# A change to a kernel

A Trainium2 kernel in raw Bass. Each change is traced through the code before it is run; then its result is given, and at the end why.

## The kernel

This version passes the check below. Parts that the changes do not touch are left out, as marked.

~~~python
from contextlib import ExitStack
import concourse.bass as bass
from concourse import mybir
ALU = mybir.AluOpType
ACT = mybir.ActivationFunctionType
AX = mybir.AxisListType
F32 = mybir.dt.float32
I32 = mybir.dt.int32
P = 128
NODES, DIM = 12500, 256
NB = -(-NODES // P)
CHUNK = 4
NCH = -(-NB // CHUNK)
ROWS = NCH * CHUNK * P
LAST = NB - (NCH - 1) * CHUNK
KC = DIM // P
# ... lines 17 to 20 left out
END = (1 << 30) - (1 << 15)
# ... lines 22 to 28 left out
LOT = 4
HELD = 21
SPAN = 32
EARLY = 20
class Ctx:
    def __init__(self, nc, stage):
        self.nc, self.stage, self.stack, self.sems = nc, stage, ExitStack(), []
    def __enter__(self):
        self.stack.__enter__()
        return self
    def __exit__(self, *e):
        if e[0] is None and self.sems:
            self.nc.all_engine_barrier()
            self.nc.clear_and_free_semaphores(self.sems)
            self.nc.all_engine_barrier()
        return self.stack.__exit__(*e)
    def sb(self, name, shape, dt=F32):
        return self.stack.enter_context(self.nc.sbuf_tensor(f"{self.stage}_{name}", list(shape), dt))
    def ps(self, name, shape, dt=F32):
        return self.stack.enter_context(self.nc.psum_tensor(f"{self.stage}_{name}", list(shape), dt))
    def sem(self, name):
        self.sems.append(self.nc.alloc_semaphore(f"{self.stage}_{name}"))
        return self.sems[-1]
class Link:
    def __init__(self, eng, sem, base=0):
        self.eng, self.sem, self.base, self.n = eng, sem, base, 0
    def on(self, eng):
        self.eng = eng
# ... lines 57 to 62 left out
    K = {
        "ident": c.sb("ident", [P, P]), "ones": c.sb("ones", [P, P]),
        "iota": c.sb("iota", [P, P]), "iotai": c.sb("iotai", [P, P], I32),
        "low": c.sb("low", [P, 1]), "eps": c.sb("eps", [P, 1]), "bneps": c.sb("bneps", [P, 1]),
    }
# ... lines 68 to 91 left out
    edges = full + (rest > 0)
# ... lines 93 to 106 left out
        loaded, numbered, made, stepped, turned, moved = (
            c.sem(n) for n in ("loaded", "numbered", "made", "stepped", "turned", "moved"))
# ... lines 109 to 227 left out
class FirstTables:
    SLOTS, LOT, STORES = 7, 8, 4
    def __init__(self, nc, K, name, xin, ws, table, copies):
        self.nc, self.K, self.name, self.ws, self.copies = nc, K, name, ws, copies
        self.xv, self.tv = (t.rearrange("(b p) d -> p b d", p=P) for t in (xin, table))
        self.N = table.shape[0] // P // 2
        self.pairs = [range(s * self.LOT, min(s * self.LOT + self.LOT, self.N)) for s in range(self.SLOTS)]
        assert self.pairs[-1].stop == self.N and len(self.pairs[-1]) > 0
        self.done = [p.stop for p in self.pairs]
    def place(self, c):
        L, C = self.LOT, self.ws.shape[2]
        self.x = [c.sb(f"x{s}", [P, 2, DIM]) for s in range(2 * L)]
        self.xn = [c.sb(f"xn{s}", [P, 2, DIM]) for s in range(L)]
        self.xT = [c.sb(f"xT{h}", [P, KC, 2, P]) for h in range(2)]
# ... lines 242 to 245 left out
        self.xTp = [c.ps(f"xTp{h}", [P, KC, 2, P]) for h in range(2)]
        self.hp = [c.ps(f"hp{j}", [P, 512]) for j in range(2)]
        self.x_in = [c.sem(f"x_in{s}") for s in range(2 * L)]
        self.stored = [c.sem(f"stored{s}") for s in range(self.STORES)]
# ... lines 250 to 260 left out
    def store(self, pool):
        for n in range(self.N):
            pool.wait_ge(self.h_copied, n + 1)
            pool.dma_start(self.tv[:, 2 * n:2 * n + 2, :], self.rows[n % self.STORES][:, :, :])\
                .then_inc(self.stored[n % self.STORES], 16)
        for s in range(self.STORES):
            pool.wait_ge(self.stored[s], 16 * len(range(s, self.N, self.STORES)))
# ... lines 268 to 361 left out
class RouterOrder:
    SLOTS, LOCAL, SEP, PIECES, BURST = 6, 4, 32, 7, 7
    def __init__(self, nc, K, c, name, words, src, dst, sorted_keys, seps, firsts, start, count):
        self.nc, self.K, self.src, self.dst, self.start, self.count = nc, K, src, dst, start, count
# ... lines 366 to 371 left out
        SEP = self.SEP
# ... lines 373 to 383 left out
        self.below, self.at = c.sb(f"{name}below", [P, NB]), c.sb(f"{name}at", [P, NB])
# ... lines 385 to 433 left out
        for q, bank in enumerate(banks):
# ... lines 435 to 438 left out
    def vector(self, dve, banks):
        nc, K, keys, M = self.nc, self.K, self.keys, self.M
        tt, ts = nc.vector.tensor_tensor, nc.vector.tensor_scalar
        link = Link(dve, self.made)
        stepped, moved, turned = self.stepped, self.moved, self.turned
# ... lines 444 to 535 left out
        below, at, SEP = self.below, self.at, self.SEP
# ... lines 537 to 570 left out
        for a in (0, NB // 2):
            count_below(a, a + NB // 2, SEP, self.near[:, a:a + NB // 2, :])
            if a:
                link(tt(self.ends[:, :], at[:, :], below[:, :], ALU.add))
                dve.sem_inc(self.ended, 1)
            yield
        yield
        yield
        dve.wait_ge(self.start_in, 32)
# ... lines 580 to 593 stand in the diff
        self.src = c.sb("resrc", [P, cols], I32)
        self.rows = c.sb("rerows", [P, cols, X])
        self.first = c.sb("refirst", [P, cols])
        self.tmpn = c.sb("retmpn", [P, NB])
# ... lines 598 to 619 left out
    def keep_nodes(self, act):
        self.nc.scalar.copy(self.nodes, self.made).then_inc(self.moved, 1)
        act.wait_ge(self.moved, 1)
    SPLIT = 22
    def split_keys(self, dve):
        nc, cols, has, first, tmpn = self.nc, self.cols, self.has, self.first, self.tmpn
        dst, dstf, inner, before = self.dst, self.dstf, self.lone, self.run
        link = Link(dve, self.ready)
        ts, tt, copy = nc.vector.tensor_scalar, nc.vector.tensor_tensor, nc.vector.tensor_copy
# ... lines 629 to 656 left out
    LOTS, AHEAD = 8, 4
    def fetch(self, pool, outputs):
        nc, G = self.nc, self.G
# ... lines 660 to 681 left out
    def store(self, sp, g, col, n):
        sp.wait_ge(self.piece_done, g + 1)
        sp.dma_start(self.rsum.rearrange("(p c) w -> p c w", p=P)[:, bass.ds(col, n), :],
                     self.rows[:, bass.ds(col, n), :]).then_inc(self.kept, 16)
# ... lines 686 to 690 left out
        nc, H, W, X = self.nc, self.H, self.W, self.X
# ... lines 692 to 694 left out
        first, inner, low = self.first[:, bass.ds(col, n)], self.inner[:, 0:n], self.low[:, 0:n]
# ... lines 696 to 719 left out
        nc, H, W, D = self.nc, self.H, self.W, self.D
# ... lines 721 to 736 left out
        nc, K, H, W, D, X, NG = self.nc, self.K, self.H, self.W, self.D, self.X, self.NG
        col, n = self.span(NG)
        with Ctx(nc, "rf") as c:
            turned = c.ps("turned", [P, 3, P])
            backp = c.ps("backp", [P, 2, W])
            wide = c.sb("wide", [P, 2, W])
            state = c.sb("state", [P, 3, P])
            high, total = c.sb("high", [P, P + 1]), c.sb("total", [P, P + 1])
            step = c.sb("step", [P, 2, P])
# ... lines 746 to 828 left out
        parts, at = [], 0
# ... lines 830 to 836 left out
        srcf, low, pads, step = (spare(q) for q in range(2, 6))
# ... lines 838 to 842 left out
        before = c.sb("before", [P, 1])
# ... lines 844 to 858 left out
        here, there, after = nodef[:, 1:cols + 1], nodef[:, 0:cols], nodef[:, 2:cols + 2]
# ... lines 860 to 931 left out
                def take(g):
                    f, k = groups[g]
                    dve.wait_ge(turned, g + 1)
                    copy(views[f][:, k:k + 4, :], turnp[g % 4][:, :, :]).then_inc(taken, 1)
# ... lines 936 to 996 left out
def sum_messages(nc, K, name, tiles, H, table, lay, sums, room, beside, landed, begun=0):
    W, R, D, G, T = DIM + H, DIM + 2 * H, DIM // H, H // 4, SPAN
    N = tiles // T
    LOTS, LEAD, BANKS, RING = T // LOT, 3, 4, 4
    HEAD = T // 2
    STEPS = 19
    WC, AC = slice(DIM, DIM + H), slice(DIM, DIM + 2 * H)
    HELD = 4
# ... lines 1005 to 1011 left out
        mark, keep = ([side[a][:, :, q] for a in range(2)] for q in range(2))
# ... lines 1013 to 1018 left out
        fill, fwd, ad, bwd = (c.sb(n, [P, G, P]) for n in ("fill", "fwd", "ad", "bwd"))
# ... lines 1020 to 1022 left out
        heads, cinb = c.sb("heads", [P, G, T]), c.sb("cinb", [P, G, T])
# ... lines 1024 to 1036 left out
        held = [c.sem(f"held{s}") for s in range(HELD)]
# ... lines 1038 to 1391 left out
class Sums:
    def __init__(self, nc, c, sums, lasts, acc):
        self.nc, self.rows, self.lasts, self.acc = nc, sums.rearrange("r (u w) -> (r u) w", u=LOT), lasts, acc
        self.arrived = [c.sem(f"sums_arrived{s}") for s in range(2)]
        self.ready = c.sem("sums_ready")
        self.b, self.n, self.due = 0, 0, [0, 0]
    def fetch(self, pool, blocks):
        s = self.n % 2
        if self.n >= 2:
            pool.wait_ge(self.arrived[s], self.due[s])
        for b in range(self.b, self.b + blocks):
            self.nc.gpsimd.indirect_dma_start(self.acc[:, b % self.acc.shape[1], :], None, self.rows,
                                              bass.IndirectOffsetOnAxis(ap=self.lasts[:, b:b + 1], axis=0))\
                .then_inc(self.arrived[s], 16)
        self.b, self.n, self.due[s] = self.b + blocks, self.n + 1, self.due[s] + 16 * blocks
    def fetch_now(self, pool, blocks):
        self.fetch(pool, blocks)
        s = (self.n - 1) % 2
        pool.wait_ge(self.arrived[s], self.due[s])
        pool.sem_inc(self.ready, 1)
    def landed(self, eng, n, blocks):
        eng.wait_ge(self.arrived[n % 2], 16 * blocks * (n // 2 + 1))
def begin(nc, c, x, xp, arena, fill, layers):
# ... lines 1415 to 1417 left out
    take = extra * DIM // 100
# ... lines 1419 to 1421 left out
    with Ctx(nc, "begin") as s:
        loaded, ch = s.sem("loaded"), s.sem("ch")
        work = []
        for w, att_src, att_dst, ws, at in layers:
            F = w.shape[1]
# ... lines 1427 to 1458 left out
def node_tables(nc, K, name, xin, ws, table, bias):
    N, XS, HS = NB // 2, 4, 4
    assert NB % 2 == 0
    C, TW = ws.shape[2], table.shape[1]
    with Ctx(nc, name) as c:
        x = [c.sb(f"x{s}", [P, 2, DIM]) for s in range(XS)]
        xn = [c.sb(f"xn{h}", [P, 2, DIM]) for h in range(2)]
        xT = [c.sb(f"xT{h}", [P, KC, 2, P]) for h in range(2)]
# ... lines 1467 to 1473 left out
        xTp = [c.ps(f"xTp{h}", [P, KC, 2, P]) for h in range(2)]
        hp = [[c.ps(f"hp{h}{j}", [P, 512]) for j in range(2)] for h in range(2)]
# ... lines 1476 to 1480 left out
        stored = [c.sem(f"stored{s}") for s in range(HS)]
        xv = xin.rearrange("(b p) d -> p b d", p=P)
        tv = table.rearrange("(b p) d -> p b d", p=P)
        with nc.Block() as block:
# ... lines 1485 to 1567 left out
            def _(pe):
# ... lines 1569 to 1575 left out
                def multiply(n):
                    pe.wait_ge(xT_copied, n + 1)
                    if n >= 2:
                        pe.wait_ge(h_copied, n - 1)
# ... lines 1580 to 1583 left out
                    mm.then_inc(h_ready, 1)
# ... lines 1585 to 1589 left out
            @block.gpsimd
            def _(pool):
                for n in range(N):
                    pool.wait_ge(h_copied, n + 1)
# ... lines 1594 to 1605 stand in the diff
        begins = c.sb("begins", [P, NB])
        dest = c.sem("dest")
        RH, edges = fill.shape[1], fill.shape[0]
        par = c.sb("par", [P, DIM])
        ring = lambda n, shape, size=R: [c.sb(f"{n}{s}", shape) for s in range(size)]
        x, t = (ring(n, [P, 2, DIM]) for n in "xt")
        room = arena[:, arena.shape[1] - 4 * R * DIM:].rearrange("p (q s j d) -> p q s j d", q=2, s=R, j=2)
        y, u = ([room[:, q, s, :, :] for s in range(R)] for q in range(2))
        at = arena.shape[1] - 4 * R * DIM - 4 * DIM
        xn = [arena[:, at + s * 2 * DIM:at + (s + 1) * 2 * DIM].rearrange("p (j d) -> p j d", j=2) for s in range(2)]
        xT = ring("xT", [P, KC, 2, P])
        stats, mv, sd, rstd, off = (ring(n, [P, 2, w]) for n, w in (
# ... lines 1618 to 1625 stand in the diff
             "par_in", "inverted", "divided", "counted", "var_ready", "sd_ready", "scaled", "off_ready",
             "normed", "gained", "done", "counted2", "var2_ready", "sd2_ready", "scaled2", "off2_ready", "xn_ready",
             "xT_ready", "xT_copied", "h_ready", "h_copied", "kept", "placed"))
        xT_kept = [c.sem(f"xT_kept{s}") for s in range(R)]
        x_in = [c.sem(f"x_in{s}") for s in range(R)]
        stored = [c.sem(f"stored{s}") for s in range(R)]
        blocks = lambda d: d.rearrange("(b p) d -> p b d", p=P)
        xv, ov, tv = blocks(xin), blocks(xout), blocks(table)
        heads = lambda a: a.rearrange("p b (h d) -> p b h d", h=H)
        gains = par[:, :].unsqueeze(1).to_broadcast([P, 2, DIM])
        with nc.Block() as block:
            @block.sync
            def _(sp):
                def load(n):
                    sp.dma_start(x[n % R][:, :, :], xv[:, 2 * n:2 * n + 2, :]).then_inc(x_in[n % R], 16)
                sp.dma_start(par[:, :], gamma.partition_broadcast(P)).then_inc(par_in, 16)
                for n in range(R):
                    load(n)
                for n in range(R, N + LATE):
# ... lines 1645 to 1661 stand in the diff
                    sums.fetch(pool, 2)
                for n in range(N):
                    if n + AHEAD < N:
                        if n + AHEAD >= KEPT:
                            pool.wait_ge(divided, n + AHEAD - KEPT + 1)
                        sums.fetch(pool, 2)
                    if n == 0:
                        pool.wait_ge(dest, 4)
                    pool.wait_ge(h_copied, n + 1)
# ... lines 1671 to 1677 left out
            def _(act):
                def root(n):
                    act.wait_ge(var_ready, n + 1)
                    nc.scalar.activation(sd[n % R][:, :, :], mv[n % R][:, :, 1:2], ACT.Sqrt,
                                         bias=K["eps"][:, 0:1]).then_inc(sd_ready, 1)
                def norm(n):
                    act.wait_ge(off_ready, n + 1)
                    if n >= R:
                        act.wait_ge(done, n - R + 1)
                    for j in range(2):
                        m = nc.scalar.activation(u[n % R][:, j, :], t[n % R][:, j, :], ACT.Identity,
                                                 bias=off[n % R][:, j, :], scale=rstd[n % R][:, j, :])
                    m.then_inc(normed, 1)
                def store(n):
                    act.wait_ge(done, n + 1)
                    act.dma_start(ov[:, 2 * n:2 * n + 2, :], y[n % R][:, :, :]).then_inc(stored[n % R], 16)
                def root2(n):
                    act.wait_ge(var2_ready, n + 1)
                    nc.scalar.activation(sd2[n % R][:, :, :], mv2[n % R][:, :, 1:2], ACT.Sqrt,
                                         bias=K["eps"][:, 0:1]).then_inc(sd2_ready, 1)
                def norm2(n):
                    act.wait_ge(off2_ready, n + 1)
                    if n >= 2:
                        act.wait_ge(xT_ready, n - 1)
                    for j in range(2):
                        m = nc.scalar.activation(xn[n % 2][:, j, :], y[n % R][:, j, :], ACT.Identity,
                                                 bias=off2[n % R][:, j, :], scale=rstd2[n % R][:, j, :])
# ... lines 1705 to 1732 stand in the diff
                    pe.wait_ge(xT_copied, n + 1)
                    if n >= 2:
# ... lines 1735 to 1748 stand in the diff
                def invert(n):
                    sums.landed(dve, n, 2)
                    nc.vector.reciprocal(rden[:, 2 * n:2 * n + 2, :], held(n)[:, :, DIM:DIM + H])\
                        .then_inc(inverted, 1)
# ... lines 1753 to 1779 left out
                def finish(n):
                    dve.wait_ge(x_in[n % R], 16 * (n // R + 1))
                    if n >= R:
                        dve.wait_ge(stored[n % R], 16 * (n // R))
                        dve.wait_ge(xn_ready, n - R + 1)
                    dve.wait_ge(gained, n + 1)
                    tt(y[n % R][:, :, :], u[n % R][:, :, :], x[n % R][:, :, :], ALU.add).then_inc(done, 1)
                def spread2(n):
                    dve.wait_ge(done, n + 1)
# ... lines 1789 to 1802 left out
                        op0=ALU.mult, op1=ALU.mult).then_inc(off2_ready, 1)
                link = Link(dve, dest)
                link(nc.vector.tensor_scalar(begins[:, :], count[:, :], 0.0, None, ALU.is_gt))
                link(nc.vector.tensor_scalar(begins[:, :], begins[:, :], -float(FAR), float(FAR), ALU.mult, ALU.add))
# ... lines 1807 to 1818 stand in the diff
    link(m)
    dve.sem_inc(passed, 1)
    for j in range(J):
        m = nc.vector.bn_aggr(mv[:, j, :], stats[:, j, :])
    m.then_inc(var_ready, 1)
    dve.wait_ge(sd_ready, count)
# ... lines 1825 to 1828 left out
def mixing_weights(nc, c, name, arena, wr, br, w1, b1, bn1, w2, b2, bn2, wo, bo):
    NE = w1.shape[0]
    size = NE * KC * DIM
    big = [arena[:, q * size:(q + 1) * size] for q in range(3)]
    w = {"wrs": c.sb(f"{name}wrs", [P, KC, NE]), "brs": c.sb(f"{name}brs", [P, NE]), "bos": c.sb(f"{name}bos", [P, NE, DIM]),
         "par": c.sb(f"{name}par", [P, 2, 5, NE * KC]), "w_in": c.sem(f"{name}w_in"), "big_in": [c.sem(f"{name}big_in{q}") for q in range(3)],
         "rest": arena[:, 3 * size:],
         "big": [t.rearrange("p (e k h) -> p e k h", e=NE, k=KC) for t in big]}
    loads = [(w["wrs"][:, :, :], wr.rearrange("(k p) e -> p k e", p=P)), (w["brs"][:, :], br.partition_broadcast(P)),
# ... lines 1838 to 1842 left out
    def issue(sp):
        with nc.allow_non_contiguous_dma("features of a parameter go to the partitions"):
            for o, d in loads:
                sp.dma_start(o, d).then_inc(w["w_in"], 16)
# ... lines 1847 to 1850 left out
def mix_experts(nc, K, name, acc, H, bias, xin, xout, beta, lifted, w, order, sums):
    wrs, brs, bos, w_in = w["wrs"], w["brs"], w["bos"], w["w_in"]
    w1s, w2s, wos = w["big"]
    NE = brs.shape[1]
    par = w["par"][:, :, :, :].rearrange("p l q (e k) -> p l q e k", k=KC)
    NT = CHUNK * P
    YPC = 2 * NE
    LINKS, XLINKS, AHEAD = 6, 6, 2
    at = lambda i, J: slice(i % HELD * CHUNK, i % HELD * CHUNK + J)
    with Ctx(nc, name) as c:
        scale, shift = c.sb("scale", [P, 2, NE, KC]), c.sb("shift", [P, 2, NE, KC])
        x, xn = (c.sb(n, [P, CHUNK, DIM]) for n in ("x", "xn"))
        par_a, rden = c.sb("bias", [P, DIM]), c.sb("rden", [P, CHUNK, H])
        par_b = c.sb("beta", [P, DIM])
        chunks = w["rest"][:, 0:5 * KC * NT].rearrange("p (q k t) -> p q k t", q=5, k=KC)
        xT, h1s, h2s = chunks[:, 0, :, :], [chunks[:, 1 + j, :, :] for j in range(2)], [chunks[:, 3 + j, :, :] for j in range(2)]
        D = DIM // H
# ... lines 1868 to 1872 left out
        yp = [c.ps(f"yp{m}", [P, 2, DIM]) for m in range(2)]
# ... lines 1874 to 1884 left out
        with nc.Block() as block:
# ... lines 1886 to 1903 left out
                def store(i, J=CHUNK):
                    pool.wait_ge(ysum_ready, i + 1)
                    rows = acc[:, at(i, J), 0:DIM]
                    pool.dma_start(ov[:, bass.ds(i * CHUNK, J), :], rows).then_inc(stored, 16)
                    pool.wait_ge(stored, i * 16 + 16)
                    nc.gpsimd.tensor_tensor(rows, rows, par_b[:, :].unsqueeze(1).to_broadcast([P, J, DIM]), ALU.add)\
                        .then_inc(raised, 1)
                    pool.wait_ge(raised, i + 1)
                    pool.dma_start(lv[:, bass.ds(i * CHUNK, J), :], rows).then_inc(lifted_out, 16)
# ... lines 1913 to 1954 left out
                def step(i, J, later):
                    act.wait_ge(scores_ready, i + 1)
                    nc.scalar.activation(wgt[:, 0:J, :], wgt[:, 0:J, :], ACT.Exp).then_inc(exp_ready, 1)
                    for e in range(NE):
                        for l, (pp, hs, ready, done) in enumerate(((h1p, h1s, h1_ready, h1_done),
                                                                   (h2p, h2s, h2_ready, h2_done))):
                            for m in range(KC):
                                act.wait_ge(ready, i * (NE * KC) + e * KC + m + 1)
                                nc.scalar.activation(hs[e % 2][:, m, 0:J * P], pp[m][:, 0:J * P], ACT.Relu,
                                                     bias=shift[:, l, e, m:m + 1], scale=scale[:, l, e, m:m + 1])\
                                  .then_inc(done, 1)
                        if e == 1 and later:
                            root(i + 1, later)
                    if later:
                        copy_xT(i + 1, later)
# ... lines 1970 to 2042 left out
            def _(dve):
# ... lines 2044 to 2071 left out
                def step(i, J, later, looped=False):
# ... lines 2073 to 2086 left out
                    for e in range(NE):
# ... lines 2088 to 2094 left out
                        for q in range(Q):
# ... lines 2096 to 2101 left out
                            m.then_inc(y_used, 1)
# ... lines 2103 to 2106 left out
                    dve.wait_ge(y_used, now(NE))
# ... lines 2108 to 2122 left out
def expert_weights(nc, c, name, arena, w1, b1, w2, b2):
    NE, _, HID = w1.shape
    HC = HID // P
    at, parts = 0, []
# ... lines 2127 to 2129 left out
    w = {"w1s": parts[0].rearrange("p (e k h) -> p e k h", e=NE, k=KC),
         "w2s": parts[1].rearrange("p (e k h) -> p e k h", e=NE, k=HC),
         "b2s": parts[2].rearrange("p (e d) -> p e d", e=NE), "b1s": c.sb(f"{name}b1s", [P, NE * HC]),
         "w_in": c.sem(f"{name}w_in"), "rest": arena[:, at:]}
    loads = [(parts[0].rearrange("p (g h) -> p g h", h=HID), w1.rearrange("e (k p) h -> p (e k) h", p=P)),
             (parts[1].rearrange("p (g h) -> p g h", h=DIM), w2.rearrange("e (k p) h -> p (e k) h", p=P)),
             (parts[2], b2.rearrange("e d -> (e d)").partition_broadcast(P)),
             (w["b1s"][:, :], b1.rearrange("e (k p) -> p (e k)", p=P))]
    w["loads"] = len(loads)
    def issue(sp):
        with nc.allow_non_contiguous_dma("features of a bias go to the partitions"):
# ... lines 2141 to 2147 stand in the diff
    b1s = w["b1s"][:, :].rearrange("p (e k) -> p e k", e=NE)
    hid = w["rest"][:, 0:2 * HC * NT].rearrange("p (q k t) -> p q k t", q=2, k=HC)
    at = 2 * HC * NT + 2 * CHUNK * DIM
# ... lines 2151 to 2156 stand in the diff
        hp = [c.ps(f"hp{m}", [P, NT]) for m in range(HC)]
        yp = [c.ps(f"yp{m}", [P, 2, DIM]) for m in range(2)]
        names = ("h_ready", "h_done", "y_ready", "y_used", "z_ready", "z_free", "stored")
        h_ready, h_done, y_ready, y_used, z_ready, z_free, stored = (c.sem(n) for n in names)
        xT_in = [c.sem(f"xT_in{j}") for j in range(2)]
        zv = z.rearrange("(b p) f -> p b f", p=P)
        with nc.Block() as block:
            @block.sync
            def _(sp):
# ... lines 2166 to 2172 stand in the diff
                def step(i, J, later, g=None):
                    if later:
                        if i > 0:
                            sp.wait_ge(h_ready, i * (NE * HC))
# ... lines 2177 to 2183 stand in the diff
                    if g is not None:
                        edges.store(sp, g, g * G, G)
                G, LAG, NG = edges.G, edges.LAG, edges.NG
                for i in range(LAG):
                    step(i, CHUNK, CHUNK)
                edges.load(sp, 0, 0, G)
# ... lines 2190 to 2202 stand in the diff
                def step(i, J, g=None):
                    for e in range(NE):
                        for m in range(HC):
                            act.wait_ge(h_ready, i * (NE * HC) + e * HC + m + 1)
                            nc.scalar.activation(hs[e % 2][:, m, 0:J * P], hp[m][:, 0:J * P], ACT.Gelu,
                                                 bias=b1s[:, e, m:m + 1])\
                              .then_inc(h_done, 1)
                        if e == 2 and g is not None:
                            edges.weigh(act, g, edges.G)
                edges.keep_nodes(act)
                act.wait_ge(w_in, 16 * w["loads"])
                for i in range(edges.LAG):
# ... lines 2215 to 2221 stand in the diff
                    pe.wait_ge(xT_in[i % 2], 16 * (CHUNK // 2) * (i // 2) + 16 * (J // 2))
                def hidden(i, e, J):
                    for m in range(HC):
                        pe.wait_ge(h_done, i * (NE * HC) + e * HC + m + 1)
                        for k in range(KC):
                            mm = nc.tensor.matmul(hp[m][:, 0:J * P], w1s[:, e, k, m * P:(m + 1) * P], xT[i % 2][:, k, 0:J * P],
                                                  start=(k == 0), stop=(k == KC - 1))
                        mm.then_inc(h_ready, 1)
                def step(i, J, later):
                    Q = J // 2
                    for e in range(NE):
                        if e + 1 < NE:
                            hidden(i, e + 1, J)
                        elif later:
                            arrived(i + 1, later)
                            hidden(i + 1, 0, later)
                        pe.wait_ge(h_done, i * (NE * HC) + (e + 2) * HC)
                        for j in range(J):
                            if j % 2 == 0:
                                pe.wait_ge(y_used, i * (2 * NE) + Q * e + j // 2 + (1 if Q == 2 or e == 0 else 2))
                            for k in range(HC):
                                mm = nc.tensor.matmul(yp[j // 2][:, j % 2, :], hs[e % 2][:, k, j * P:(j + 1) * P],
                                                      w2s[:, e, k, :], start=(k == 0), stop=(k == HC - 1))
                            if j % 2:
                                mm.then_inc(y_ready, 1)
# ... lines 2247 to 2256 stand in the diff
                dve.sem_inc(y_used, 2)
                dve.sem_inc(z_free, 2)
                dve.wait_ge(w_in, 16 * w["loads"])
                def step(i, J, g=None, pair=None, half=0):
                    Q = J // 2
                    for e in range(NE):
                        dve.wait_ge(z_free, i * NE + e + 1)
                        for q in range(Q):
                            dve.wait_ge(y_ready, i * (2 * NE) + Q * e + q + 1)
                            nc.vector.tensor_tensor(zs[e % 2][:, 2 * q:2 * q + 2, :], yp[q][:, :, :],
                                                    b2s[:, e, :].unsqueeze(1).to_broadcast([P, 2, DIM]), ALU.add)\
                              .then_inc(y_used, 1)
                        dve.wait_ge(y_used, i * (2 * NE) + Q * (e + 1) + 2)
                        dve.sem_inc(z_ready, 1)
                        if e == 1 and g is not None:
                            edges.highs(dve, g, g * G, G, (edges.rows_in[half], pair * (16 * G) + 16 * G))
                        if e == 3 and g is not None:
                            edges.sums(dve, g, g * G, G)
                G, LAG, NG = edges.G, edges.LAG, edges.NG
                assert NE == 4
                edges.split_keys(dve)
                for i in range(LAG):
                    step(i, CHUNK)
# ... lines 2280 to 2287 stand in the diff
    N, XS, YS, DS, LATE = NB // 2, 12, 4, 2, 2
    REST = NODES - (NB - 1) * P
    assert NB % 2 == 0 and REST > 0 and all(a % 2 == 0 for a, _ in PARTS)
    with Ctx(nc, name) as c:
        sums = c.sb("sums", [P, NB, X])
# ... lines 2293 to 2301 left out
        held = arena.shape[1] // (2 * NE * DIM)
        zs = [arena[:, s * 2 * NE * DIM:(s + 1) * 2 * NE * DIM].rearrange("p (j f) -> p j f", j=2)
# ... lines 2304 to 2315 left out
        stored = [c.sem(f"stored{s}") for s in range(YS)]
        xv, zv = xin.rearrange("(b p) d -> p b d", p=P), z.rearrange("(b p) f -> p b f", p=P)
        ov = out[0:(NB - 2) * P, :].rearrange("(b p) d -> p b d", p=P)
        with nc.Block() as block:
            @block.sync
            def _(sp):
                for q, a in enumerate((bias, gamma, beta)):
                    sp.dma_start(par[:, q, :], a.partition_broadcast(P)).then_inc(par_in, 16)
                for n in range(N):
                    s = n % XS
                    if n >= XS:
                        sp.wait_ge(begun, n - XS + 1)
# ... lines 2328 to 2362 left out
                def store(n):
                    s = n % YS
                    act.wait_ge(done, n + 1)
                    if n < N - 1:
                        act.dma_start(ov[:, 2 * n:2 * n + 2, :], y[s][:, :, :]).then_inc(stored[s], 16)
                    else:
                        act.dma_start(out[(NB - 2) * P:(NB - 1) * P, :], y[s][:, 0, :]).then_inc(stored[s], 16)
                        act.dma_start(out[(NB - 1) * P:NODES, :], y[s][0:REST, 1, :]).then_inc(stored[s], 16)
# ... lines 2371 to 2482 left out
def gnn_two_layers(nc, a, out):
    def dram(name, shape, dt=F32):
        return nc.dram_tensor(name, shape, dt).ap()
    with Ctx(nc, "k") as c:
        K = make_constants(nc, c)
        xs = [dram(f"x{j}", (ROWS, DIM)) for j in range(4)]
        heads = [a[f"L{q}_gnn_att_src"].shape[0] for q in range(2)]
        H, NE = a["L1_ffn_att_src"].shape
        F = H * NE
        arena = c.sb("arena", [P, 2 * SPAN * (DIM + 2 * max(heads))])[:, :]
        sizes = [KC * (DIM + 2 * n) for n in heads]
        room = c.sb("ws", [P, sum(sizes)])[:, :]
        wide = [room[:, sum(sizes[:q]):sum(sizes[:q + 1])].rearrange("p (k f) -> p k f", k=KC) for q in range(2)]
        wide.append(c.sb("wsr", [P, KC, F + 2 * H])[:, :, :])
        fill = dram("rfill", (a["L1_ffn_edge_index"].shape[1], H))
# ... lines 2498 to 2507 left out
        experts, load_experts = expert_weights(nc, c, "f1", arena, a[f + "W1"], a[f + "b1"], a[f + "W2"], a[f + "b2"])
# ... lines 2509 to 2513 left out
        rstart, rcount = c.sb("rstart", [P, NB]), c.sb("rcount", [P, NB])
# ... lines 2515 to 2523 left out
        lasts = c.sb("lasts", [P, NB], I32)[:, :]
        sums = [dram(f"sums{q}", (tiles // LOT * P, LOT * (DIM + heads[q]))) for q in range(2)]
        htab = [dram(f"htab{q}", (NB * P, DIM + 2 * heads[q])) for q in range(2)]
        with Ctx(nc, "g0") as g:
# ... lines 2528 to 2531 left out
            acc = g.sb("acc", [P, HELD * CHUNK, DIM + heads[0]])
# ... lines 2533 to 2542 left out
        C = F + 2 * H
        table = dram("rtab", (NB * P, C))
        turned = dram("turned", (NB // 2, P, KC * 2 * P))
        made = arena[:, NE * a["L1_ffn_W1"].shape[2] * (KC + DIM // P) + NE * DIM:][:, 0:NB * C]\
            .rearrange("p (b w) -> p b w", w=C)
        with Ctx(nc, "g1") as g:
            node_tables(nc, K, "g1nt", xs[2], wide[1], htab[1], a["L1_gnn_bias"])
            acc = g.sb("acc", [P, HELD * CHUNK, DIM + heads[1]])
# ... lines 2551 to 2561 stand in the diff
            rsum = dram("rsum", (RE, C))
# ... lines 2563 to 2569 stand in the diff
_INS = ['x', 'src', 'dst', 'L0_gnn_W', 'L0_gnn_att_src', 'L0_gnn_att_dst', 'L0_gnn_bias', 'L0_ffn_Wr', 'L0_ffn_br',
        'L0_ffn_W1', 'L0_ffn_b1', 'L0_ffn_g1', 'L0_ffn_be1', 'L0_ffn_m1', 'L0_ffn_v1', 'L0_ffn_W2', 'L0_ffn_b2',
        'L0_ffn_g2', 'L0_ffn_be2', 'L0_ffn_m2', 'L0_ffn_v2', 'L0_ffn_Wo', 'L0_ffn_bo', 'L1_gnn_W', 'L1_gnn_att_src',
        'L1_gnn_att_dst', 'L1_gnn_bias', 'L1_gnn_gamma', 'L1_gnn_beta', 'L1_ffn_W_gat', 'L1_ffn_att_src',
        'L1_ffn_att_dst', 'L1_ffn_b_gat', 'L1_ffn_ln_gamma', 'L1_ffn_ln_beta', 'L1_ffn_W1', 'L1_ffn_b1', 'L1_ffn_W2',
        'L1_ffn_b2', 'L1_ffn_edge_index']
def kernel(**inputs):
# ... lines 2577 to 2582 left out
    for name in _INS:
        a = _np.ascontiguousarray(inputs[name])
        arrays[f"in_{name}_dram"] = a
        args[name] = nc.dram_tensor(f"in_{name}_dram", a.shape, _mybir.dt.from_np(a.dtype),
                                    kind="ExternalInput").ap()
# ... lines 2588 to 2591 left out
~~~

## The check

Each version is built for the chip and then run in the instruction-level simulator with its race detector on. The run must end, and the outputs must be finite and agree with the reference within bounds. A version can fail by a data race, a semaphore race, a deadlock, NaN or inf, wrong values, a read of memory that it has not written, or a refusal by the build. The simulator fills memory that was never written with NaN and refuses most reads of bytes that still belong to an earlier tile. The race detector takes semaphore waits and drains, with what follows from them, as order. Queue order serves between TensorE's matmuls and transposes, except in the row-tile case below; on another engine it does not order a compute instruction's write after an earlier compute instruction's read, whatever the distance. It also counts as data races, when nothing orders them, two engines on one PSUM bank and 32-partition quadrant, reads included; two matmuls from different row tiles of one tiling mode into one bank and quadrant; and two Pool instructions in which different Q7 cores both read or both write the same 16 partitions, the cores being counted from each operand's start partition. A wait on an engine's compute instruction covers its earlier compute instructions. Most reads of SBUF or PSUM bytes last written under another tensor's name are refused, padding included.

## Change 1, to the kernel above

~~~diff
--- before.py
+++ after.py
@@ -580,14 +580,14 @@
         link(tt(self.count[:, :], self.ends[:, :], self.start[:, :], ALU.subtract))
         yield
 class EdgeSums:
-    G, LAG = 46, 3
+    G, LAG = 50, 4
     def __init__(self, nc, K, c, cols, H, F, table, sorted_keys, start, count, nodes, made, fill, rsum, endi, has):
         self.nc, self.K, self.cols, self.H, self.table = nc, K, cols, H, table
         self.nodes, self.made = nodes, made
         self.fill, self.rsum, self.sorted_keys, self.start, self.count = fill, rsum, sorted_keys, start, count
         self.W, self.D, self.X = H + F, F // H, 2 * H + F
         self.endi, self.has = endi, has
-        self.NG = NCH - self.LAG
+        self.NG = NCH - FirstExperts.COUNT - self.LAG
         self.REST = cols - self.NG * self.G
         assert self.REST > 0 and self.NG % 2 == 0
         X, most = self.X, max(self.G, self.REST)
@@ -1594,12 +1594,80 @@
                     pool.dma_start(tv[:, 2 * n:2 * n + 2, :], rows[n % HS][:, :, 0:TW]).then_inc(stored[n % HS], 16)
                 for s in range(HS):
                     pool.wait_ge(stored[s], 16 * len(range(s, N, HS)))
-def finish_and_route(nc, K, name, acc, H, xin, xout, gamma, ws, table, keep, arena, sums, start, count, fill, starti, turned):
+class FirstExperts:
+    COUNT, BEGIN, PACE = 1, 8, 1
+    def __init__(self, nc, K, w, z, room):
+        self.nc, self.K, self.w, self.z = nc, K, w, z
+        self.NE, self.HC, self.NT = w["w1s"].shape[1], w["w2s"].shape[2], CHUNK * P
+        at, parts = 0, []
+        for n in (2 * self.HC * self.NT, 2 * CHUNK * DIM, KC * self.COUNT * self.NT):
+            parts.append(room[:, at:at + n])
+            at += n
+        self.hs = parts[0].rearrange("p (q k t) -> p q k t", q=2, k=self.HC)
+        self.zs = parts[1].rearrange("p (q j d) -> p q j d", q=2, j=CHUNK)
+        self.xT = parts[2].rearrange("p (k t) -> p k t", k=KC)
+        self.b1s = w["b1s"][:, :].rearrange("p (e k) -> p e k", e=self.NE)
+        self.zv = z.rearrange("(b p) f -> p b f", p=P)
+        done = [("hidden", 0, q) for q in range(self.HC)]
+        for t in range(self.COUNT * self.NE):
+            if t + 1 < self.COUNT * self.NE:
+                done += [("hidden", t + 1, q) for q in range(self.HC)]
+            done += [("output", t, q) for q in range(CHUNK)]
+        self.units = done
+        self.END = self.BEGIN + -(-len(done) // self.PACE)
+    def allocate(self, c):
+        self.hp = [c.ps(f"ehp{m}", [P, self.NT]) for m in range(self.HC)]
+        self.yp = [c.ps(f"eyp{m}", [P, 2, DIM]) for m in range(2)]
+        self.h_ready, self.h_done, self.y_ready, self.y_used, self.z_ready = (c.sem("e" + n) for n in (
+            "h_ready", "h_done", "y_ready", "y_used", "z_ready"))
+        self.stored = [c.sem(f"estored{q}") for q in range(2)]
+    def at(self, n):
+        a = (n - self.BEGIN) * self.PACE
+        return self.units[max(a, 0):max(a + self.PACE, 0)]
+    def wait_weights(self, eng):
+        eng.wait_ge(self.w["w_in"], 16 * self.w["loads"])
+    def hidden(self, pe, t, m):
+        i, e = divmod(t, self.NE)
+        if t > 0:
+            pe.wait_ge(self.h_done, (t - 1) * self.HC + m + 1)
+        for k in range(KC):
+            mm = self.nc.tensor.matmul(self.hp[m][:, :], self.w["w1s"][:, e, k, m * P:(m + 1) * P],
+                                       self.xT[:, k, i * self.NT:(i + 1) * self.NT], start=(k == 0), stop=(k == KC - 1))
+        mm.then_inc(self.h_ready, 1)
+    def output(self, pe, t, j):
+        e = t % self.NE
+        pe.wait_ge(self.h_done, (t + 1) * self.HC)
+        if j % 2 == 0 and t > 0:
+            pe.wait_ge(self.y_used, (t - 1) * 2 + j // 2 + 1)
+        for k in range(self.HC):
+            mm = self.nc.tensor.matmul(self.yp[j // 2][:, j % 2, :], self.hs[:, t % 2, k, j * P:(j + 1) * P],
+                                       self.w["w2s"][:, e, k, :], start=(k == 0), stop=(k == self.HC - 1))
+        if j % 2:
+            mm.then_inc(self.y_ready, 1)
+    def curve(self, act, t, m):
+        act.wait_ge(self.h_ready, t * self.HC + m + 1)
+        self.nc.scalar.activation(self.hs[:, t % 2, m, :], self.hp[m][:, :], ACT.Gelu,
+                                  bias=self.b1s[:, t % self.NE, m:m + 1]).then_inc(self.h_done, 1)
+    def take(self, dve, t, q):
+        if q == 0 and t >= 2:
+            dve.wait_ge(self.stored[t % 2], 16 * (t // 2))
+        dve.wait_ge(self.y_ready, t * 2 + q + 1)
+        self.nc.vector.tensor_tensor(self.zs[:, t % 2, 2 * q:2 * q + 2, :], self.yp[q][:, :, :],
+                                     self.w["b2s"][:, t % self.NE, :].unsqueeze(1).to_broadcast([P, 2, DIM]), ALU.add)\
+            .then_inc(self.y_used, 1)
+    def store(self, sp, t):
+        i, e = divmod(t, self.NE)
+        sp.wait_ge(self.y_used, t * 2 + 2)
+        sp.dma_start(self.zv[:, i * CHUNK:(i + 1) * CHUNK, e * DIM:(e + 1) * DIM], self.zs[:, t % 2, :, :])\
+          .then_inc(self.stored[t % 2], 16)
+def finish_and_route(nc, K, name, acc, H, xin, xout, gamma, ws, table, keep, arena, sums, start, count, fill, starti, turned, first):
     D = DIM // H
-    N, R, AHEAD, LATE, TURNED = NB // 2, 4, 24, 8, 7
+    N, R, AHEAD, LATE, TURNED, FOLLOW = NB // 2, 4, 24, 8, 7, 8
+    assert first.END + FOLLOW < N
     C, TW = ws.shape[2], table.shape[1]
     assert NB % 2 == 0 and TW == C
-    KEPT = HELD * CHUNK // 2
+    KEPT = acc.shape[1] // 2
+    assert AHEAD <= KEPT
     held = lambda n: acc[:, n % KEPT * 2:n % KEPT * 2 + 2, :]
     with Ctx(nc, name) as c:
         rden = c.sb("rden", [P, NB, H])
@@ -1618,8 +1686,12 @@
             ("stats", 6), ("mv", 2), ("sd", 1), ("rstd", 1), ("off", 1)))
         stats2, mv2, sd2, rstd2, off2 = (ring(n, [P, 2, w]) for n, w in (
             ("stats2", 6), ("mv2", 2), ("sd2", 1), ("rstd2", 1), ("off2", 1)))
-        xTp = [c.ps(f"xTp{h}", [P, KC, 2, P]) for h in range(2)]
-        hp = [c.ps(f"hp{h}", [P, 2, C]) for h in range(2)]
+        xTp = c.ps("xTp", [P, KC, 2, P])
+        both_hp = c.ps("hp", [P, 2, 2, 2 * C])
+        hp = [both_hp[:, h, :, 0:C] for h in range(2)]
+        first.allocate(c)
+        rows_of = lambda n, k, j: xT[n % R][:, k, j, :] if n >= 2 * first.COUNT else \
+            first.xT[:, k, (2 * n + j) * P:(2 * n + j + 1) * P]
         (par_in, inverted, divided, counted, var_ready, sd_ready, scaled, off_ready, normed, gained, done,
          counted2, var2_ready, sd2_ready, scaled2, off2_ready, xn_ready, xT_ready, xT_copied, h_ready, h_copied,
          kept, placed) = (c.sem(n) for n in (
@@ -1645,17 +1717,22 @@
                     if n < N:
                         sp.wait_ge(done, n - R + 1)
                         load(n)
-                    if 0 <= n - TURNED < N:
+                    if 2 * first.COUNT <= n - TURNED < N:
                         m = n - TURNED
                         sp.wait_ge(xT_copied, m + 1)
                         sp.dma_start(turned[m], xT[m % R][:, :, :, :].rearrange("p k j t -> p (k j t)"))\
                           .then_inc(xT_kept[m % R], 16)
+                    for kind, o, q in first.at(n - FOLLOW - 1):
+                        if kind == "output" and q == CHUNK - 1:
+                            first.store(sp, o)
                     if n >= LATE:
                         m = n - LATE
                         sp.wait_ge(h_copied, m + 1)
                         sp.dma_start(tv[:, 2 * m:2 * m + 2, :], keep[:, 2 * m:2 * m + 2, :]).then_inc(kept, 16)
                 for s in range(R):
-                    sp.wait_ge(xT_kept[s], 16 * len(range(s, N, R)))
+                    sp.wait_ge(xT_kept[s], 16 * len([n for n in range(s, N, R) if n >= 2 * first.COUNT]))
+                for q in range(2):
+                    sp.wait_ge(first.stored[q], 16 * (first.COUNT * first.NE // 2))
             @block.gpsimd
             def _(pool):
                 for n in range(AHEAD):
@@ -1705,28 +1782,37 @@
                     m.then_inc(xn_ready, 1)
                 def copy_xT(n):
                     act.wait_ge(xT_ready, n + 1)
-                    if n >= R:
+                    if n < 2 * first.COUNT:
+                        nc.scalar.copy(first.xT[:, :, 2 * n * P:(2 * n + 2) * P],
+                                       xTp[:, :, :, :].rearrange("p k j t -> p k (j t)")).then_inc(xT_copied, 1)
+                        return
+                    if n - R >= 2 * first.COUNT:
                         act.wait_ge(h_ready, n - R + 1)
-                        act.wait_ge(xT_kept[n % R], 16 * (n // R))
-                    nc.scalar.copy(xT[n % R][:, :, :, :], xTp[n % 2][:, :, :, :]).then_inc(xT_copied, 1)
+                        act.wait_ge(xT_kept[n % R], 16 * len(range(n - R, 2 * first.COUNT - 1, -R)))
+                    nc.scalar.copy(xT[n % R][:, :, :, :], xTp[:, :, :, :]).then_inc(xT_copied, 1)
                 def copy_h(n):
                     act.wait_ge(h_ready, n + 1)
-                    nc.scalar.copy(keep[:, 2 * n:2 * n + 2, :], hp[n % 2][:, :, :]).then_inc(h_copied, 1)
+                    nc.scalar.copy(keep[:, 2 * n:2 * n + 2, :], hp[n % 2]).then_inc(h_copied, 1)
+                first.wait_weights(act)
                 for n in range(1, N + 8):
                     for step, lag in ((root, 1), (norm, 2), (store, 3), (root2, 4), (norm2, 5), (copy_xT, 6), (copy_h, 7)):
                         if 0 <= n - lag < N:
                             step(n - lag)
+                    for kind, o, m in first.at(n - FOLLOW + 1):
+                        if kind == "hidden" and m == first.HC - 1:
+                            for m in range(first.HC):
+                                first.curve(act, o, m)
                 for s in range(R):
                     act.wait_ge(stored[s], 16 * len(range(s, N, R)))
             @block.tensor
             def _(pe):
                 def turn(n):
                     pe.wait_ge(xn_ready, n + 1)
-                    if n >= 2:
-                        pe.wait_ge(xT_copied, n - 1)
+                    if n >= 1:
+                        pe.wait_ge(xT_copied, n)
                     for k in range(KC):
                         for j in range(2):
-                            mm = nc.tensor.transpose(xTp[n % 2][:, k, j, :], xn[n % 2][:, j, k * P:(k + 1) * P],
+                            mm = nc.tensor.transpose(xTp[:, k, j, :], xn[n % 2][:, j, k * P:(k + 1) * P],
                                                      K["ident"][:, :])
                     mm.then_inc(xT_ready, 1)
                 def multiply(n):
@@ -1735,14 +1821,20 @@
                         pe.wait_ge(h_copied, n - 1)
                     for j in range(2):
                         for k in range(KC):
-                            mm = nc.tensor.matmul(hp[n % 2][:, j, :], xT[n % R][:, k, j, :], ws[:, k, :],
+                            mm = nc.tensor.matmul(hp[n % 2][:, j, :], rows_of(n, k, j), ws[:, k, :],
                                                   start=(k == 0), stop=(k == KC - 1))
                     mm.then_inc(h_ready, 1)
+                first.wait_weights(pe)
                 turn(0)
                 for n in range(N):
                     if n + 1 < N:
                         turn(n + 1)
                     multiply(n)
+                    for kind, o, q in first.at(n):
+                        if kind == "hidden":
+                            first.hidden(pe, o, q)
+                        else:
+                            first.output(pe, o, q)
             @block.vector
             def _(dve):
                 tt, stt = nc.vector.tensor_tensor, nc.vector.scalar_tensor_tensor
@@ -1807,12 +1899,16 @@
                 link(tt(begins[:, :], begins[:, :], start[:, :], ALU.add))
                 link(nc.vector.tensor_copy(starti[:, :], begins[:, :]))
                 dve.wait_ge(par_in, 16)
+                first.wait_weights(dve)
                 invert(0)
                 for n in range(N + 6):
                     for step, lag in ((divide, 0), (invert, -1), (spread, 1), (scale, 2), (gain, 3), (gather, 1), (offset, 2),
                                       (spread2, 4), (scale2, 5), (finish, 3), (gather2, 4), (offset2, 5)):
                         if 0 <= n - lag < N:
                             step(n - lag)
+                    for kind, o, j in first.at(n - FOLLOW):
+                        if kind == "output" and j % 2:
+                            first.take(dve, o, j // 2)
 def normalise(nc, K, dve, link, x, stats, mv, sd, rstd, xn, var_ready, sd_ready, passed, count, J):
     for j in range(J):
         m = nc.vector.bn_stats(stats[:, j, :], x[:, j, :])
@@ -2141,7 +2237,7 @@
             for o, d in loads:
                 sp.dma_start(o, d).then_inc(w["w_in"], 16)
     return w, issue
-def expert_outputs(nc, K, name, turned, z, w, edges, room):
+def expert_outputs(nc, K, name, turned, z, w, edges, room, begun):
     w1s, w2s, b2s, w_in = w["w1s"], w["w2s"], w["b2s"], w["w_in"]
     NE, HC = w1s.shape[1], w2s.shape[2]
     NT = CHUNK * P
@@ -2151,6 +2247,7 @@
     outs = w["rest"][:, 2 * HC * NT:at].rearrange("p (q j d) -> p q j d", q=2, j=CHUNK)
     xT = [t.rearrange("p (k t) -> p k t", k=KC) for t in (w["rest"][:, at:at + KC * NT], room[:, 0:KC * NT])]
     HALF_T = NT // 2
+    COUNT = NCH - begun
     with Ctx(nc, name) as c:
         zs = [outs[:, j, :, :] for j in range(2)]
         hs = [hid[:, j, :, :] for j in range(2)]
@@ -2166,7 +2263,7 @@
                 def load(i, J):
                     for q in range(J // 2):
                         sp.dma_start(xT[i % 2][:, :, q * HALF_T:(q + 1) * HALF_T],
-                                     turned[i * (CHUNK // 2) + q].rearrange("p (k t) -> p k t", k=KC))\
+                                     turned[(begun + i) * (CHUNK // 2) + q].rearrange("p (k t) -> p k t", k=KC))\
                           .then_inc(xT_in[i % 2], 16)
                 load(0, CHUNK)
                 edges.load_keys(sp)
@@ -2177,7 +2274,7 @@
                         load(i + 1, later)
                     for e in range(NE):
                         sp.wait_ge(z_ready, i * NE + e + 1)
-                        sp.dma_start(zv[:, bass.ds(i * CHUNK, J), e * DIM:(e + 1) * DIM], zs[e % 2][:, 0:J, :])\
+                        sp.dma_start(zv[:, bass.ds((begun + i) * CHUNK, J), e * DIM:(e + 1) * DIM], zs[e % 2][:, 0:J, :])\
                           .then_inc(stored, 16)
                         sp.wait_ge(stored, i * (16 * NE) + 16 * (e + 1))
                         sp.sem_inc(z_free, 1)
@@ -2190,13 +2287,13 @@
                 for g in range(0, NG - 2):
                     step(g + LAG, CHUNK, CHUNK, g)
                     edges.load(sp, g + 1, g * G + G, G)
-                step(NCH - 2, CHUNK, LAST, NG - 2)
+                step(COUNT - 2, CHUNK, LAST, NG - 2)
                 edges.load(sp, NG - 1, (NG - 1) * G, G)
-                step(NCH - 1, LAST, 0, NG - 1)
+                step(COUNT - 1, LAST, 0, NG - 1)
                 edges.load(sp, NG, *edges.span(NG))
             @block.gpsimd
             def _(pool):
-                assert edges.LOTS == 2 * NE and (edges.NG + 1) * edges.LOTS - 1 - edges.AHEAD <= (NCH - 1) * 2 * NE + LAST // 2 * NE
+                assert edges.LOTS == 2 * NE and (edges.NG + 1) * edges.LOTS - 1 - edges.AHEAD <= (COUNT - 1) * 2 * NE + LAST // 2 * NE
                 edges.fetch(pool, y_ready)
             @block.scalar
             def _(act):
@@ -2215,7 +2312,7 @@
                     step(i, CHUNK)
                 for g in range(0, edges.NG - 1):
                     step(g + edges.LAG, CHUNK, g)
-                step(NCH - 1, LAST, edges.NG - 1)
+                step(COUNT - 1, LAST, edges.NG - 1)
             @block.tensor
             def _(pe):
                 def arrived(i, J):
@@ -2247,10 +2344,10 @@
                 pe.wait_ge(w_in, 16 * w["loads"])
                 arrived(0, CHUNK)
                 hidden(0, 0, CHUNK)
-                for i in range(0, NCH - 2):
+                for i in range(0, COUNT - 2):
                     step(i, CHUNK, CHUNK)
-                step(NCH - 2, CHUNK, LAST)
-                step(NCH - 1, LAST, 0)
+                step(COUNT - 2, CHUNK, LAST)
+                step(COUNT - 1, LAST, 0)
             @block.vector
             def _(dve):
                 dve.sem_inc(h_done, HC)
@@ -2280,8 +2377,8 @@
                 for t in range(0, NG // 2 - 1):
                     for half in range(2):
                         step(t * 2 + (LAG + half), CHUNK, t * 2 + half, t, half)
-                step(NCH - 2, CHUNK, NG - 2, NG // 2 - 1, 0)
-                step(NCH - 1, LAST, NG - 1, NG // 2 - 1, 1)
+                step(COUNT - 2, CHUNK, NG - 2, NG // 2 - 1, 0)
+                step(COUNT - 1, LAST, NG - 1, NG // 2 - 1, 1)
 def choose_and_sum(nc, K, name, rsum, endi, has, H, NE, asn, adn, hn, bias, gamma, beta, xin, z, out, arena):
     F, X = H * NE, 2 * H + H * NE
     PARTS = ((0, 8), (8, 24), (24, 56), (56, NB))
@@ -2551,11 +2648,14 @@
             sum_messages(nc, K, "g1sm", tiles, heads[1], htab[1], lay, sums[1],
                          acc[:, :, :].rearrange("p b w -> p (b w)"), load_experts,
                          [g.sem(f"landed{a}") for a in range(2)])
-            finish_and_route(nc, K, "g1fa", acc, heads[1], xs[1], xs[3], a["L1_gnn_gamma"], wide[2],
-                             table, made, arena, Sums(nc, g, sums[1], lasts, acc), rstart, rcount, fill, starti, turned)
-        with Ctx(nc, "r") as r:
             f = "L1_ffn_"
             z = dram("z", (ROWS, NE * DIM))
+            held = 56
+            first = FirstExperts(nc, K, experts, z, acc[:, held:HELD * CHUNK, :].rearrange("p b w -> p (b w)"))
+            acc = acc[:, 0:held, :]
+            finish_and_route(nc, K, "g1fa", acc, heads[1], xs[1], xs[3], a["L1_gnn_gamma"], wide[2],
+                             table, made, arena, Sums(nc, g, sums[1], lasts, acc), rstart, rcount, fill, starti, turned, first)
+        with Ctx(nc, "r") as r:
             nodes = r.sb("nodes", [P, NB, C])[:, :, :]
             asn, hn, adn = nodes[:, :, 0:H], nodes[:, :, H:H + F], nodes[:, :, H + F:C]
             endi, has = r.sb("endi", [P, NB], I32)[:, :], r.sb("has", [P, NB])[:, :]
@@ -2563,7 +2663,7 @@
             with Ctx(nc, "re") as e:
                 edges = EdgeSums(nc, K, e, rcols, H, F, table, rsorted, rstart, rcount, nodes, made, fill,
                                  rsum, endi, has)
-                expert_outputs(nc, K, "f1", turned, z, experts, edges, room)
+                expert_outputs(nc, K, "f1", turned, z, experts, edges, room, FirstExperts.COUNT)
                 edges.finish()
             choose_and_sum(nc, K, "cs", rsum, endi, has, H, NE, asn, adn, hn, a[f + "b_gat"], a[f + "ln_gamma"],
                            a[f + "ln_beta"], xs[3], z, out, arena)
~~~

### Trace

1. Hunks in order.
- EdgeSums: `G, LAG` go from 46, 3 to 50, 4; `NG` also subtracts `FirstExperts.COUNT`.
- New class `FirstExperts`: PSUM `ehp*`, `eyp*`; five semaphores plus `estored0/1`; views of spare `acc` space.
- `finish_and_route`: new parameter `first`; `KEPT` comes from `acc.shape[1]`.
- PSUM there: `xTp` becomes one tensor; both `hp` halves become slices of one tensor `both_hp`; `rows_of` is added.
- sync: `turned` stores skip the first two pairs; expert stores are added; final waits change.
- scalar: `copy_xT` has a branch for n < 2; `copy_h` reads the new slice; curves are added.
- tensor: `turn` waits on `xT_copied` one count later; units follow `multiply`.
- vector: `first.take` is added.
- `expert_outputs`: a `begun` offset, and `COUNT` replaces `NCH`.
- Caller: `acc` is split at block 56, and `z` is declared earlier.

2. Constants. NB = 98, NCH = 25, LAST = 2, N = 49. `NG` = 25 - 1 - 4 = 20, which is even. `NG * G` goes from 22 * 46 = 1012 to 1000, so the old `REST > 0` implies the new one. `COUNT` in `expert_outputs` is 24. The Python loops give LAG 4 steps, then 18 for g, then COUNT-2 = 22 and 23: 24 steps in all. The vector pairs run t = 0..8, ending at step 16 + 5 = 21. These agree.

3. Does the spare part of `acc` hold the three views? Blocks 56..83 give 28 * (256 + heads) = 7168 + 28*heads floats. With HC = 4 the parts are 4096 + 2048 + 1024 = 7168, so they fit. The value of HC is not printed, but HC = 4 also matches `expert_outputs`, which needs the same 7168 floats from `w["rest"]`. `KEPT` is 28 and `AHEAD` 24 passes its assertion. The fetched blocks stay below 56 through `b % self.acc.shape[1]`, so the gathers never touch the expert views.

4. Unit schedule, with NE = 4 (asserted in `expert_outputs`) and HC = 4: 4 + 3*4 + 4*4 = 32 units, END = 40, and 40 + 8 < 49. Units are hidden0, hidden1, output0, hidden2, output1 and so on. PE at n = 12 runs hidden(1,0) and waits for `h_done` >= 1. ACT makes those increments in its iteration 18 (`at(11)`), after `copy_xT(12)` in the same iteration, and needs nothing from PE beyond hidden(0,3), the last unit of PE n = 11. No cycle arises.

5. Are the expert buffers ordered? curve(2) overwrites `hs` slot 0 after `h_ready` >= 9. hidden(2) stands behind output(0) on PE, so that wait covers the reads. output(1) for q = 0 waits for `y_used` >= 1, which is take(0,0). take(2) waits for `stored[0]` >= 16. Each `ehp` bank is rewritten only after `h_done` of the previous task at the same m. These close.

6. The single `xTp`: turn(n) now waits for `xT_copied` >= n, which is copy_xT(n-1), and copy_xT(n) waits for `xT_ready` >= n+1. PE and ACT alternate on that bank, for instance turn(1) after copy_xT(0). Ordered.

7. `xT` slots: for n = 6, n - R = 2, so `xT_kept[2]` must reach 16 * len(range(2, 1, -4)) = 16. That is the store of pair 2. Pairs 4 and 5 use slots 0 and 1 for the first time. Pairs 0 and 1 go to `first.xT`, and `rows_of` reads them there. hidden(0) at n = 8 comes after multiply(1) has waited on both copies.

8. Where do the two halves of `both_hp` lie? Its shape is [P, 2, 2, 2C], so half 1 starts 4C floats after half 0. C = F + 2H with F = H*NE, so C = 6H. A bank holds 512 floats, so half 1 begins in another bank only if C >= 128. A bound on C: `made` takes NB*C = 98*C floats from the arena past the weights. The arena has 64 * (256 + 2*max heads) floats; with HID = 512 the weights take 16*512 + 1024 = 9216. What remains is 7168 + 128*heads, so 98*C <= 7168 + 128*heads. For heads = 8 that gives C <= 83. So 4C is far below 512, and half 1 starts inside the first bank.
The bank count says the same: with HC = 4, `ehp` takes 4, `eyp` 2 and `xTp` 1, leaving one bank of eight for `both_hp`. The tensor holds 8C floats, so C <= 64 there and all of it lies in one bank. H and HID are not printed, yet the merging of both tensors into one points the same way.

9. Does any wait keep PE off that bank while ACT reads it? copy_h(n) waits for `h_ready` >= n+1 and reads `hp[n % 2]`. multiply(n+1) waits for `xT_copied` >= n+2 and, for n+1 >= 2, `h_copied` >= n. The latter is copy_h(n-1), not copy_h(n).
Take n = 2. multiply(2) writes half 0 and raises `h_ready` to 3. copy_h(2) on ACT may then read half 0. PE goes on: turn(4), then multiply(3), which waits for `xT_copied` >= 4 and `h_copied` >= 2 and writes half 1.
Does `xT_copied` >= 4 imply copy_h(2)? In ACT iteration 9 the order is copy_xT(3), then copy_h(2), so copy_xT(3) comes first and implies nothing about copy_h(2).
Does turn(4) help? It waits for `xn_ready` >= 5 and `xT_copied` >= 4. norm2(4) stands in ACT iteration 9 (lag 5), before copy_xT(3) and copy_h(2). So it does not order them either.
The other direction: copy_h(2) requires only `h_ready` >= 3, while multiply(3) raises it to 4. Nothing orders copy_h(2) and multiply(3).

10. Both touch all 128 partitions, hence the same bank in every quadrant. The Trainium skill's PSUM page states that a TensorE write against a ScalarE read in one bank and quadrant is a collision even at disjoint columns, and that the guard must be by bank, not address. Before the change each half was its own tensor; now the double buffering by columns gives no protection. The pattern recurs already at n = 0: multiply(1) has no `h_copied` wait at all, against copy_h(0).

11. Remaining places. Final waits on `first.stored`: each gets two stores, 16 * 2, matching 16 * (1*4//2). `zv` columns and the `turned` offset `(begun + i) * 2` agree. SBUF growth from G 46 to 50 cannot be summed from the printed lines.

12. Weighing. Schedules, counts and expert buffers close. The fault is the shared `both_hp` bank: multiply(n+1) on PE and copy_h(n) on ACT are unordered from the first pairs on, independent of timing. Besides the SBUF sum of step 11, what remains open is whether C is so large that half 1 falls into another bank, which the arena size speaks against. The forecast is a data race reported as a PSUM bank conflict.

Verdict before the run: it fails with a data race (chance of passing: 7 in 100).

### Result

The version failed with a data race.

~~~text
PsumBankConflict: PSUM bank conflict (core 0): PE WRITE(g1fa_hp) and the earlier Activation READ(g1fa_hp) both use PSUM bank 1, partitions 0-31, and nothing orders them: the earlier instruction is Activation instruction #6229 and engine PE is only synchronized with Activation instructions through #6228.
Prior Instruction I-71786 : ACT TensorCopy wait:S[g1fa_h_ready]>=1 out=[dt.float32@k_arena_set+9216:[[17408, 128], [1, 48]]] in=[dt.float32@g1fa_hp_set:[[192, 128], [48, 2], [1, 24]]]  update:S[g1fa_h_copied]++1
Current Instruction I-72743 :  PE Matmult wait:S[g1fa_xT_copied]>=2 out=[dt.float32@g1fa_hp_set+96:[[192, 128], [1, 24]]] in=[dt.float32@k_wsr_set:[[48, 128], [1, 24]], dt.float32@g1_acc_set+21184:[[22176, 128], [1, 128]]] start_tensor_calc=True stop_tensor_calc=False tile_size=(128, 128) tile_position=(0, 0) 
~~~

## Trying a fix

Steps 8 to 10 found this. The message shows `copy_h(0)`, Activation #6229, against `multiply(1)` at `g1fa_hp_set+96`, both in bank 1; PE is ordered only through #6228. With the eight banks taken, `multiply(n)` must wait for `copy_h(n-1)`, from n = 1.

~~~diff
--- before.py
+++ after.py
@@ -1818,6 +1818,6 @@
                 def multiply(n):
                     pe.wait_ge(xT_copied, n + 1)
-                    if n >= 2:
-                        pe.wait_ge(h_copied, n - 1)
+                    if n >= 1:
+                        pe.wait_ge(h_copied, n)
                     for j in range(2):
                         for k in range(KC):
~~~

`h_copied` >= n completes `copy_h(n-1)` before PE rewrites the bank, and `h_ready` orders the next read. The new risk is a cycle: `copy_h(n-1)` stands in ACT iteration n + 6 behind `norm2(n+1)` and `copy_xT(n)`, which need only `turn(n)`, issued before `multiply(n-1)`. Earlier curves need PE units through n - 1, so none arises. A fault in the later, partly printed `EdgeSums` stage could still show. Chance of passing: 88 in 100.

The patched version passed the check.

The pass confirms the cure: the wait orders every reuse of the bank, and the rest of the change ran with it; the patched version was not run on a chip. It gives up the overlap of `multiply(n)` with `copy_h(n-1)`, so the second half of `both_hp` buys nothing. In the forecast, "which need only `turn(n)`" is false: `norm2(n+1)` also waits for `off2_ready`, and `copy_xT(n)` from n = 6 for `h_ready` and `xT_kept`. The curves ahead of `copy_h(n-1)` need PE units only through n - 2, not n - 1. Some of the vector lines behind `off2_ready` are left out, so the absence of a cycle through them rests on the pass.

## Why change 1 failed

The deciding rule, in the check and the skill's PSUM page, is one engine at a time per bank and quadrant. Before the change the halves were two tensors, `hp0` and `hp1`, and in separate banks, or the check would have refused that version for the same unordered pair, so a wait two pairs back was enough.

That page measures wrong data and an error for such overlaps, disjoint columns included, so a chip is exposed too. This kernel on a chip: not run.

The trace in hindsight. Steps 8 to 10 decided it, and they hold; step 10 even gave the reported pair.

Steps 3, 4 and 8 rested on HC = 4, HID = 512 and unprinted head counts. The message bears these out: the row step of 48 floats gives C = 24 and so H = 4, and `keep` starts at arena float 9216, as computed. The `acc` row of 22176 floats is 84 * 264, so heads are 8. The operand offset 21184 equals 56 * 264 + 4096 + 2048 + 256, which fits HC = 4. The doubt left in step 12 is closed. The SBUF sum left open in step 11 did not stop the build, and the patched version passed with G at 50.

To carry over. When double-buffered PSUM tensors are merged into one to save banks, compute the halves' byte offsets: if they share a bank and a 32-partition quadrant, one engine's access to one half must be ordered against another engine's access to the other half, as column separation does not protect it.
